# A change to a kernel

A Trainium2 kernel in raw Bass. Each change is traced through the code before it is run; then its result is given, and at the end why.

## The inputs

The reference program's inputs, by name, type and shape:

~~~text
x: float32 [4, 1024, 512]
ctx_1024: float32 [4, 64, 512]
mask_BxSxS2_bk0: bool [4, 1024, 64]
L0_attn_in_proj_w: float32 [2048, 512]
L0_attn_conv_w: float32 [1024, 128, 4]
L0_attn_conv_b: float32 [1024]
L0_attn_ln_g: float32 [1024]
L0_attn_ln_b: float32 [1024]
L0_attn_fc_w: float32 [512, 1024]
L0_attn_fc_b: float32 [512]
L0_attn_cproj_w: float32 [1024, 512]
L0_attn_cproj_b: float32 [1024]
L0_attn_out_w: float32 [512, 1024]
L0_xattn_Wq: float32 [512, 512]
L0_xattn_bq: float32 [512]
L0_xattn_Wk: float32 [512, 512]
L0_xattn_bk: float32 [512]
L0_xattn_Wv: float32 [512, 512]
L0_xattn_bv: float32 [512]
L0_xattn_Wo: float32 [512, 512]
L0_xattn_bo: float32 [512]
L0_ffn_Wg: float32 [512, 8]
L0_ffn_We: float32 [512, 512]
L0_ffn_be: float32 [512]
~~~

## The kernel

This version passes the check below. Parts that the changes do not touch are left out, as marked.

~~~python
from contextlib import ExitStack
import concourse.bass as bass
from concourse import mybir
ALU = mybir.AluOpType
ACT = mybir.ActivationFunctionType
AX = mybir.AxisListType
F32 = mybir.dt.float32
F16 = mybir.dt.float16
BF16 = mybir.dt.bfloat16
P = 128
B, S, D = 4, 1024, 512
I = 1024
MID = 512
TAPS, GROUPS = 4, 8
KEYS, HEADS = 64, 8
E = 8
CAP = B * S // E
EPS = 1e-5
TILE = 512
SUBS = TILE // P
HALVES = S // TILE
# ... lines 22 to 28 stand in the diff
BIG = 1e30
W_SCALE = 2.0 ** 8
LN_SCALE = 2.0 ** 8
P_SCALE = 2.0 ** 6
H_SCALE = 2.0 ** 7
MID_SCALE = 2.0 ** 6
W2_SCALE = H_SCALE * W_SCALE / MID_SCALE
# ... lines 36 to 40 left out
def at_least(eng, sem, value):
    if isinstance(value, int) and value <= 0:
        return
    eng.wait_ge(sem, value)
def product3(pe, out, chunks, start=True, stop=True):
    last = len(chunks) - 1
    for n, (l_hi, l_lo, r_hi, r_lo) in enumerate(chunks):
        pe.matmul(out, l_hi, r_hi, start=start and n == 0, stop=False)
        pe.matmul(out, l_hi, r_lo, start=False, stop=False)
        mm = pe.matmul(out, l_lo, r_hi, start=False, stop=stop and n == last)
    return mm
# ... lines 52 to 54 left out
):
    x_v = x.rearrange("b (h s p) d -> b h p s d", h=HALVES, p=P)
    x1_dram = nc.dram_tensor("x1_scratch", (B * HALVES, P, SUBS, D), F32).ap()
    out_v = out.rearrange("b (s p) d -> (b s) p d", p=P)
    m_dram = nc.dram_tensor("m_scratch", (B, P, 2, KD, HEADS * KEYS), F16).ap()
    vw_dram = nc.dram_tensor("vw_scratch", (B, P, 2, PAIRS, D), F16).ap()
    top = ExitStack()
    with top:
        def sem(name):
            return top.enter_context(nc.semaphore(name))
        def sb_in(stack):
            return lambda name, shape, dt=F32: stack.enter_context(nc.sbuf_tensor(name, shape, dt))
        bank = [top.enter_context(nc.psum_tensor(f"bank{n}", [P, 512], F32)) for n in range(8)]
# ... lines 68 to 77 left out
        xs = sb("xs", [P, HALVES, SUBS, D])
        xn = sb("xn", [P, SUBS, D])
# ... lines 80 to 83 left out
        in_w = sb("in_w", [P, 2, KD, 2 * I], F16)
        conv_fc_w = sb("conv_fc_w", [P, 2 * GROUPS * TAPS * P + 2 * KI * MID], F16)
        conv_w = conv_fc_w[:, 0:2 * GROUPS * TAPS * P].rearrange("p (t g k o) -> p t g k o", t=2, g=GROUPS, k=TAPS)
        fc_w = conv_fc_w[:, 2 * GROUPS * TAPS * P:].rearrange("p (t k n) -> p t k n", t=2, k=KI)
        m_w = in_w[:, :, :, :].rearrange("p t k n -> p (t k n)").rearrange(
            "p (b t k n) -> p b t k n", b=B, t=2, k=KD)
        vw_w = conv_fc_w[:, :].rearrange("p (b t k n) -> p b t k n", b=B, t=2, k=PAIRS)
        mid_stack = ExitStack()
        mb = sb_in(mid_stack)
        out_w = mb("out_w", [P, 2, KI, D], F16)
        w2 = mb("w2", [P, 2, KD, D], F16)
        fc_g_row = mb("fc_g_row", [P, MID])
# ... lines 96 to 101 stand in the diff
        bn_done, mv_done, va_done, rs_done = sem("bn_done"), sem("mv_done"), sem("va_done"), sem("rs_done")
        nm_done, nb_done = sem("nm_done"), sem("nb_done")
        xn_done = sem("xn_done")
        resid_done = sem("resid_done")
# ... lines 106 to 111 stand in the diff
        h_hi, h_lo, h_sq, h_sum, q_sum = sem("h_hi"), sem("h_lo"), sem("h_sq"), sem("h_sum"), sem("q_sum")
        stats_done = sem("stats_done")
        ln2_mneg, ln2_e2, ln2_msq, ln2_v, ln2_r = (sem("ln2_mneg"), sem("ln2_e2"), sem("ln2_msq"),
                                                   sem("ln2_v"), sem("ln2_r"))
        fc_done, t_done, u_done, silu_done = sem("fc_done"), sem("t_done"), sem("u_done"), sem("silu_done")
# ... lines 117 to 124 stand in the diff
            pe.wait_ge(xn_done, SUBS * t + s + 1)
            at_least(pe, xt_lo, SUBS * t + s)
            for k in range(KD):
                tr = pe.transpose(XT_B[:, k * P:(k + 1) * P], xn[:, s, k * P:(k + 1) * P], ident[:, :])
            tr.then_inc(xt_tr, 1)
        def xt_hi_part(act, t, s):
            act.wait_ge(xt_tr, SUBS * t + s + 1)
            at_least(act, ipg, GROUPS * t)
            act.activation(xT[:, 0, :, s * P:(s + 1) * P],
                           XT_B[:, :].rearrange("p (k n) -> p k n", k=KD), ACT.Copy)\
               .then_inc(xt_hi, 1)
        def normalise_x(act, t, half, s):
# ... lines 137 to 139 left out
            act.activation(xn[:, s, :], xs[:, half, s, :], ACT.Identity, bias=nb[:, s:s + 1],
                           scale=rs[:, s:s + 1]).then_inc(xn_done, 1)
# ... lines 142 to 145 left out
        def ln_var(dve, t):
            carry(dve, pad_dve[:, :], (bn_done, SUBS * t + SUBS), (xn_done, SUBS * t))
            for s in range(SUBS):
                ins = dve.bn_aggr(mv[:, s, :], bn[:, s, :])
# ... lines 150 to 154 left out
        def xt_lo_part(dve, t, s):
            dve.wait_ge(xt_hi, SUBS * t + s + 1)
            r = slice(s * P, (s + 1) * P)
            dve.tensor_tensor(xT[:, 1, :, r], XT_B[:, :].rearrange("p (k n) -> p k n", k=KD),
                              xT[:, 0, :, r], ALU.subtract).then_inc(xt_lo, 1)
# ... lines 160 to 165 left out
        def residual(pool, t, half):
            for s in range(SUBS):
                pool.wait_ge(xn_done, SUBS * t + s + 1)
                pool.tensor_tensor(xs[:, half, s, :], xs[:, half, s, :], out_b_row[:, :], ALU.add)\
# ... lines 170 to 198 stand in the diff
        p_job = sem("p_job")
        p_hi = sem("p_hi")
        p_evac = sem("p_evac")
# ... lines 202 to 207 stand in the diff
        K_JOB, V_JOB, HB_JOB, M_JOB = 0, KD, 2 * KD, 2 * KD + PAIRS
        VW_JOB = M_JOB + KD * PAIRS
        FC_B_JOB, FC_G_JOB, OUT_B_JOB = [VW_JOB + B * PAIRS + n for n in range(3)]
        W2_JOB = OUT_B_JOB + 1
        JOBS = W2_JOB + KD
        def job_bank(n):
# ... lines 214 to 225 stand in the diff
                return hi, lo, raw_conv[:, q * 2048:(q + 1) * 2048], W_SCALE
            if n < IN_PIECE:
                q = n - OUT_PIECE
# ... lines 229 to 235 stand in the diff
        def vw_out(n):
            return vw_stage[:, n % VW_SLOTS, :, :]
        def prep_over(eng):
            eng.wait_ge(p_evac, JOBS)
            eng.wait_ge(p_wlo, PIECES)
        def prep_sp(sp):
# ... lines 242 to 249 stand in the diff
                sp.dma_start(vec[:, 4 * KI + n * KD:4 * KI + (n + 1) * KD], v).then_inc(landed["small"], 16)
            sp.dma_start(ident[:, :], ident_in).then_inc(landed["small"], 16)
            sp.dma_start(tri_f, tri_in).then_inc(landed["small"], 16)
            sp.dma_start(prio[:, :], prio_in).then_inc(landed["small"], 16)
            sp.dma_start(masku[:, :, :], mask).then_inc(landed["small"], 16)
            sp.dma_start(fc_b_row[:, :], fc_b.partition_broadcast(P)).then_inc(landed["small"], 16)
# ... lines 256 to 262 stand in the diff
                sp.wait_ge(p_evac, M_JOB + PAIRS * (m + 1))
                for b in range(B):
                    sp.dma_start(m_dram[b, :, :, m, :], m_stage[m % 2][:, b, :, :]).then_inc(m_stored[m % 2], 16)
            out_raw = out_wT.rearrange(kn, p=P)
            for n in range(B * PAIRS):
                sp.wait_ge(p_evac, VW_JOB + n + 1)
                sp.dma_start(vw_dram[n // PAIRS, :, :, n % PAIRS, :], vw_out(n)).then_inc(vw_stored[n % VW_SLOTS], 16)
# ... lines 270 to 272 left out
                if n in (1, 7):
                    q = slice(0, KI // 2) if n == 1 else slice(KI // 2, KI)
                    sp.dma_start(raw_out[:, q, :], out_raw[:, q, :]).then_inc(landed["outw"], 16)
            sp.dma_start(xs[:, 0, :, :], x_v[0, 0]).then_inc(x_landed[0], 16)
# ... lines 277 to 287 stand in the diff
            pool.memset(vbd, 0.0).then_inc(p_const, 1)
            pool.memset(ones_b[:, :], 1.0).then_inc(p_const, 1)
# ... lines 290 to 295 stand in the diff
            def slot(n):
                at_least(pe, p_evac, n - 7)
# ... lines 298 to 305 stand in the diff
                    if k == KD - 1:
                        mm.then_inc(p_job, 1)
            pe.wait_ge(landed["wv"], 16)
            for m in range(KD):
                o = slot(V_JOB + m)[:, 0:B * KEYS]
                for k in range(KD):
                    mm = pe.matmul(o, wv_r[:, k, m * P:(m + 1) * P], ctx[:, k, :], start=(k == 0), stop=(k == KD - 1))
                mm.then_inc(p_job, 1)
            pe.wait_ge(p_evac, K_JOB + KD)
            for c in range(PAIRS):
                o = slot(HB_JOB + c)
                pe.matmul(o[:, :], bqv[:, c:c + 1].to_broadcast([P, P]), kbd[:, c, :, :].rearrange("p b n -> p (b n)"),
                          start=True, stop=True).then_inc(p_job, 1)
            pe.wait_ge(landed["wq"], 16)
            for m in range(KD):
                for c in range(PAIRS):
                    o = slot(M_JOB + PAIRS * m + c)
                    pe.matmul(o[:, :], wq_r[:, c, m * P:(m + 1) * P], kbd[:, c, :, :].rearrange("p b n -> p (b n)"),
                              start=True, stop=True).then_inc(p_job, 1)
            pe.wait_ge(landed["wo"], 16)
            pe.wait_ge(p_evac, V_JOB + KD)
            for b in range(B):
# ... lines 328 to 337 stand in the diff
            pe.wait_ge(p_wlo, FC_PIECE + FC_N)
            o = slot(FC_G_JOB)
            for k in range(KI):
                for q in range(2):
                    mm = pe.matmul(o[:, :], ones16[:, :], fc_w[:, q, k, :], start=(k + q == 0),
                                   stop=(k == KI - 1 and q == 1))
            mm.then_inc(p_job, 1)
            pe.wait_ge(p_vec, 5)
            pe.wait_ge(p_wlo, OUT_PIECE + OUT_N)
            product3(pe, slot(OUT_B_JOB)[:, :],
# ... lines 348 to 351 left out
            for m in range(KD):
                o = slot(W2_JOB + m)
                for k in range(KI):
                    if m == KD - 1 and k == KI // 2:
                        transpose_x(pe, 0, 2)
                    mm = pe.matmul(o[:, :], raw_cproj[:, k, m * P:(m + 1) * P], raw_out[:, k, :],
                                   start=(k == 0), stop=(k == KI - 1))
                mm.then_inc(p_job, 1)
# ... lines 360 to 364 left out
            transpose_x(pe, 0, 3)
            pe.wait_ge(p_whi, PIECES)
            pe.wait_ge(p_wlo, PIECES)
# ... lines 368 to 373 stand in the diff
                    n = PAIRS * m + c
                    act.wait_ge(p_job, M_JOB + n + 1)
                    if m < 2:
                        act.wait_ge(p_evac, V_JOB + KD)
                    else:
                        act.wait_ge(m_stored[m % 2], 16 * B)
# ... lines 380 to 386 stand in the diff
            for n in range(B * PAIRS):
                act.wait_ge(p_job, VW_JOB + n + 1)
                if n >= VW_SLOTS:
                    act.wait_ge(vw_stored[n % VW_SLOTS], 16 * (n // VW_SLOTS))
                act.activation(vw_out(n)[:, 0, :], job_bank(VW_JOB + n)[:, :],
                               ACT.Copy, scale=W_SCALE).then_inc(p_hi, 1)
                if n == 0:
# ... lines 394 to 403 stand in the diff
                act.wait_ge(vw_stored[n], 16 * B * PAIRS // VW_SLOTS)
            for m in range(KD):
# ... lines 406 to 419 stand in the diff
        def prep_dve(dve):
            def split(n):
                hi, lo, raw, scale = piece(n)
                dve.wait_ge(p_whi, n + 1)
                dve.scalar_tensor_tensor(lo, raw, scale, hi, ALU.mult, ALU.subtract).then_inc(p_wlo, 1)
            dve.memset(ones1[:, :], 1.0).then_inc(p_vec, 1)
            dve.wait_ge(landed["small"], 16 * SMALL)
            dve.tensor_scalar(g256[:, :], ln_gv, W_SCALE, None, ALU.mult).then_inc(p_vec, 1)
            dve.tensor_scalar(conv_bs[:, :], conv_bv, P_SCALE * W_SCALE, None, ALU.mult).then_inc(p_vec, 1)
            dve.tensor_copy(tri[:, :], tri_f).then_inc(p_vec, 1)
            for job, bd, bias, scale, const in ((K_JOB, kbd, bkv, 0.125 * W_SCALE, 1), (V_JOB, vbd, bvv, 1.0, 2)):
                dve.wait_ge(p_const, const)
                for m in range(KD):
                    dve.wait_ge(p_job, job + m + 1)
                    for q in range(2):
                        r = slice(64 * q, 64 * q + 64)
                        ins = dve.tensor_scalar(
# ... lines 437 to 439 left out
            for c in range(PAIRS):
                dve.wait_ge(p_job, HB_JOB + c + 1)
                dve.tensor_scalar(hbias[:, :, c * P:(c + 1) * P],
                                  job_bank(HB_JOB + c)[:, :].rearrange("p (b n) -> p b n", b=B),
                                  1.0 / W_SCALE, None, ALU.mult).then_inc(p_evac, 1)
            for m in range(KD):
                for c in range(PAIRS):
                    n = PAIRS * m + c
                    dve.wait_ge(p_hi, n + 1)
                    dve.tensor_tensor(m_out(n)[:, :, 1, :], job_bank(M_JOB + n)[:, :].rearrange("p (b n) -> p b n", b=B),
                                      m_out(n)[:, :, 0, :], ALU.subtract).then_inc(p_evac, 1)
                for k in (2 * m, 2 * m + 1):
                    split(FC_PIECE + k)
            for n in range(B * PAIRS):
# ... lines 454 to 460 stand in the diff
               .then_inc(p_vec, 1)
            for n in range(OUT_N):
                split(OUT_PIECE + n)
            dve.wait_ge(p_job, FC_B_JOB + 1)
            dve.tensor_tensor(fc_b_row[:, :], job_bank(FC_B_JOB)[:, :], fc_b_row[:, :], ALU.add).then_inc(p_evac, 1)
            dve.wait_ge(p_job, FC_G_JOB + 1)
            dve.tensor_scalar(fc_g_row[:, :], job_bank(FC_G_JOB)[:, :], H_SCALE, None, ALU.mult).then_inc(p_evac, 1)
# ... lines 468 to 473 left out
            for m in range(KD):
                if m >= 2:
                    xt_lo_part(dve, 0, m - 2)
                if m == KD - 1:
                    split(IN_PIECE + 2)
                    split(IN_PIECE + 3)
                    xt_lo_part(dve, 0, 2)
                dve.wait_ge(p_hi, (KD + B) * PAIRS + m + 1)
                dve.scalar_tensor_tensor(w2[:, 1, m, :], job_bank(W2_JOB + m)[:, :], W2_SCALE,
                                         w2[:, 0, m, :], ALU.mult, ALU.subtract).then_inc(p_evac, 1)
                if m == 1:
                    split(IN_PIECE)
                    split(IN_PIECE + 1)
            xt_lo_part(dve, 0, 3)
# ... lines 488 to 495 stand in the diff
        hsum = ab("hsum", [P, TILE])
        qsum = ab("qsum", [P, TILE])
        hT = ab("hT", [P, 2, KI, TILE], F16)
        mneg = ab("mneg", [P, SUBS])
        msq = ab("msq", [P, SUBS])
        e2 = ab("e2", [P, SUBS])
# ... lines 502 to 516 stand in the diff
            with sp.Fori(1, B - 1) as b:
                for half in range(HALVES):
                    tile(b, half, x_v[b + 1, half])
            tile(B - 1, 0, x1_dram[0])
            sp.wait_ge(ipg, TILES * GROUPS)
            sp.dma_start(m_w[:, 0], m_dram[0]).then_inc(m_landed[0], 16)
            sp.wait_ge(conv_done, TILES * GROUPS)
# ... lines 524 to 532 stand in the diff
                o = bank[1 if gate_half else 0]
                if g == 0:
                    at_least(pe, t_done, SUBS * t)
                    if not gate_half:
                        pe.wait_ge(xt_lo, SUBS * t + SUBS)
                elif gate_half:
# ... lines 539 to 562 stand in the diff
                    pe.wait_ge(h_done, GROUPS * t + GROUPS - 3 + s)
                r = slice(s * P, (s + 1) * P)
                for g in range(KI):
                    if s == 0:
                        pe.wait_ge(h_lo, GROUPS * t + g + 1)
                    mm = product3(pe, bank[s][:, :], [(hT[:, 0, g, r], hT[:, 1, g, r],
                                                       fc_w[:, 0, g, :], fc_w[:, 1, g, :])],
                                  start=(g == 0), stop=(g == KI - 1))
                mm.then_inc(fc_done, 1)
            def stats(t):
                pe.wait_ge(h_sum, GROUPS * t + GROUPS)
                pe.wait_ge(q_sum, GROUPS * t + GROUPS)
                for n, v in enumerate((hsum, qsum)):
                    for s in range(SUBS):
                        c = n * SUBS + s
                        mm = pe.matmul(ST_B[:, c:c + 1], v[:, s * P:(s + 1) * P], ones1[:, :],
                                       start=True, stop=True)
                mm.then_inc(stats_done, 1)
            def out_h(t, s):
# ... lines 582 to 586 left out
                mm = product3(pe, bank[OUT_BANK[s]][:, :],
# ... lines 588 to 639 left out
        def a_act(act):
            def mt_hi_part(t, s):
                act.wait_ge(mt_tr, SUBS * t + s + 1)
                at_least(act, out_done, SUBS * t + max(s - 1, 0))
                act.activation(mT[:, s % 2, 0, :, :], MT_B[:, :].rearrange("p (k n) -> p k n", k=KD),
                               ACT.Copy, scale=MID_SCALE).then_inc(mt_hi, 1)
# ... lines 646 to 652 stand in the diff
                    if g < GROUPS:
# ... lines 654 to 667 stand in the diff
                        act.activation(hT[:, 0, q, :], hh[:, q % 2, :], ACT.Copy,
                                       scale=H_SCALE / (P_SCALE * W_SCALE)).then_inc(h_hi, 1)
                        at_least(act, q_sum, GROUPS * t + max(q - 1, 0))
                        act.activation(sq[:, q % 2, :], hh[:, q % 2, :], ACT.Square,
                                       scale=1.0 / (P_SCALE * W_SCALE)).then_inc(h_sq, 1)
# ... lines 673 to 694 left out
        def a_dve(dve):
            def p_part(t, half, g):
                n = GROUPS * t + g + 1
# ... lines 698 to 723 stand in the diff
                                         hT[:, 0, g, :], ALU.mult, ALU.subtract).then_inc(h_lo, 1)
            def ln2_stats(t):
                dve.wait_ge(stats_done, t + 1)
                dve.tensor_scalar(mneg[:, :], ST_B[:, 0:SUBS], -1.0 / (P_SCALE * W_SCALE * I), None, ALU.mult)\
                   .then_inc(ln2_mneg, 1)
                dve.tensor_scalar(e2[:, :], ST_B[:, SUBS:2 * SUBS], FC_SQ / I, EPS * FC_SQ, ALU.mult, ALU.add)\
# ... lines 730 to 734 left out
                dve.wait_ge(ln2_e2, t + 1)
                dve.tensor_tensor(v2[:, :], e2[:, :], msq[:, :], ALU.subtract).then_inc(ln2_v, 1)
# ... lines 737 to 749 stand in the diff
                dve.scalar_tensor_tensor(mT[:, s % 2, 1, :, :], MT_B[:, :].rearrange("p (k n) -> p k n", k=KD),
                                         MID_SCALE, mT[:, s % 2, 0, :, :], ALU.mult, ALU.subtract)\
                   .then_inc(mt_lo, 1)
            def x1_part(t, half, s):
# ... lines 754 to 767 stand in the diff
                        ln_var(dve, t + 1)
                    if g >= 1:
# ... lines 770 to 848 left out
        bias = cb_("bias", [P, 2, HEADS, KEYS])
# ... lines 850 to 855 left out
        e8, den, rden = cb_("e8", [P, E]), cb_("den", [P, 1]), cb_("rden", [P, 1])
        kv, kept, gk, gf = cb_("kv", [P, E]), cb_("kept", [P, 1]), cb_("gk", [P, 1]), cb_("gf", [P, 1])
# ... lines 858 to 875 left out
                                                          sem("sub_done"), sem("ex_done"))
        su_done, ri_done, rw_done, pr_done, bo_done = (sem("su_done"), sem("ri_done"), sem("rw_done"),
# ... lines 878 to 887 stand in the diff
            return not isinstance(j, int) or 0 <= j < NSUB
        AHEAD = SUBS
# ... lines 890 to 902 left out
        def b_sp(sp):
            kn = "(k p) n -> p k n"
# ... lines 905 to 907 left out
            def step(b, k, j):
# ... lines 909 to 921 left out
        def b_pe(pe):
# ... lines 923 to 931 left out
            def step(b, k, j):
# ... lines 933 to 966 left out
                if real(w):
# ... lines 968 to 972 left out
                    at_least(pe, den_done, w)
                    product3(pe, R_B[:, 0:E], pairs(x3, wg_w, KD)).then_inc(r_done, 1)
                    at_least(pe, y_done, w)
                    product3(pe, WE_B[:, :], pairs(x3, we_w, KD)).then_inc(we_done, 1)
                    pe.wait_ge(oh_done, w + 1)
                    at_least(pe, kept_done, w)
                    pe.wait_ge(seen_done, w + 1)
                    pe.matmul(LOC_B[:, 0:E], tri[:, :], oh[:, :], start=True, stop=False)
# ... lines 981 to 989 stand in the diff
                act.wait_ge(w_landed["we"], 16)
                act.activation(we_w[:, 0, :, :], we_raw[:, :, :], ACT.Copy, scale=W_SCALE).then_inc(c_hi, 1)
                act.wait_ge(w_landed["wg"], 16)
                act.activation(wg_w[:, 0, :, :], wg_raw[:, :, :], ACT.Copy, scale=W_SCALE).then_inc(c_hi, 1)
            def normalise(n, q, src, xn, rs, nb, nb_done, tr, xn_done):
                act.wait_ge(nb_done, n + 1)
                at_least(act, tr, n - 1)
                act.activation(xn[:, q, :], src, ACT.Identity, bias=nb[:, q:q + 1], scale=rs[:, q:q + 1])\
# ... lines 998 to 1002 left out
            def step(b, k, j):
# ... lines 1004 to 1029 left out
        def b_pool(pool):
# ... lines 1031 to 1038 left out
            def step(b, k, j):
# ... lines 1040 to 1058 left out
                if real(s):
                    q = (k - S_AT) % 4
                    pool.wait_ge(rw_done, s + 1)
                    pool.tensor_tensor(ex[:, q, :, :], ex[:, q, :, :],
                                       rw[:, (k - S_AT) % 2, :].unsqueeze(2).to_broadcast([P, HEADS, KEYS]),
                                       ALU.mult).then_inc(pr_done, 1)
                if real(l):
# ... lines 1066 to 1068 left out
                        pool.wait_ge(xn_done, TILES * SUBS + l + 1)
                    r = xr[:, (k - LN2_AT) % RING, :]
                    pool.tensor_tensor(r, r, bo_row[:, :], ALU.add).then_inc(bo_done, 1)
# ... lines 1072 to 1078 stand in the diff
                    pool.wait_ge(y_done, w + 1)
                    r = xr[:, (k - WE_AT) % RING, :]
                    pool.tensor_tensor(r, r, gbe[:, :], ALU.add).then_inc(yb_done, 1)
            pool.wait_ge(c_mask, 1)
            pool.wait_ge(landed["small"], 16 * SMALL)
            steps(pool, step)
        def b_dve(dve):
            a_over(dve)
            dve.tensor_scalar(maskb[:, :, :], masku[:, :, :], BIG, -BIG, ALU.mult, ALU.add).then_inc(c_mask, 1)
            dve.memset(seen[:, :], 0.0).then_inc(seen_done, 1)
# ... lines 1089 to 1110 left out
            def step(b, k, j):
# ... lines 1112 to 1176 left out
                if real(w):
                    dve.wait_ge(den_done, w + 1)
                    dve.reciprocal(rden[:, :], den[:, :]).then_inc(rden_done, 1)
                    dve.wait_ge(loc_done, w + 1)
                    dve.scalar_tensor_tensor(kv[:, :], LOC_B[:, 0:E], float(CAP), oh[:, :], ALU.is_le, ALU.mult,
                                             accum_out=kept[:, :]).then_inc(kept_done, 1)
                    dve.tensor_tensor(seen[:, :], seen[:, :], oh[:, :], ALU.add).then_inc(seen_done, 1)
# ... lines 1184 to 1190 stand in the diff
                    dve.wait_ge(gk_done, w + 1)
                    r = xr[:, (k - WE_AT) % RING, :]
                    dve.scalar_tensor_tensor(r, WE_B[:, :], gk[:, :], r, ALU.mult, ALU.add).then_inc(y_done, 1)
            steps(dve, step)
# ... lines 1195 to 1221 left out
def kernel(**inputs):
# ... lines 1223 to 1229 left out
    conv = g["L0_attn_conv_w"].reshape(GROUPS, P, P, TAPS)
# ... lines 1231 to 1269 left out
~~~

## The check

Each version is built for the chip and then run in the instruction-level simulator with its race detector on. The run must end, and the outputs must be finite and agree with the reference within bounds. A version can fail by a data race, a semaphore race, a deadlock, NaN or inf, wrong values, a read of memory that it has not written, or a refusal by the build. The simulator fills memory that was never written with NaN and refuses most reads of bytes that still belong to an earlier tile.

## Change 1, to the kernel above

~~~diff
--- before.py
+++ after.py
@@ -22,7 +22,8 @@
 TILES = B * HALVES
 KD = D // P
 KI = I // P
-HALO = TAPS - 1
+HALF = TILE // 2
+HALO = TAPS // 2
 BSUBS = S // P
 NSUB = B * BSUBS
 PAIRS = HEADS // 2
@@ -96,6 +97,7 @@
         fc_b_row = mb("fc_b_row", [P, MID])
         out_b_row = mb("out_b_row", [P, D])
         conv_bs = mb("conv_bs", [P, GROUPS])
+        conv_d = mb("conv_d", [P, 2, GROUPS, TAPS // 2, P], F16)
         ones1 = mb("ones1", [P, 1])
         zero = mb("zero", [P, TILE])
         x_landed = [sem(f"x_landed{h}") for h in range(HALVES)]
@@ -106,6 +108,8 @@
         xt_tr, xt_hi, xt_lo = sem("xt_tr"), sem("xt_hi"), sem("xt_lo")
         iph, ipg = sem("iph"), sem("ipg")
         p_hi_done, p_lo_done, p_halo, p_ready = sem("p_hi_done"), sem("p_lo_done"), sem("p_halo"), sem("p_ready")
+        d_done, d_hi, d_lo = sem("d_done"), sem("d_hi"), sem("d_lo")
+        q2_done, o_done, eo_done = sem("q2_done"), sem("o_done"), sem("eo_done")
         gate_done = sem("gate_done")
         conv_done = sem("conv_done")
         h_done = sem("h_done")
@@ -117,8 +121,9 @@
         mt_tr, mt_hi, mt_lo = sem("mt_tr"), sem("mt_hi"), sem("mt_lo")
         h_used = sem("h_used")
         out_done, x1_done, x1_stored = sem("out_done"), sem("x1_done"), sem("x1_stored")
-        m_landed, vw_landed = [sem(f"m_landed{n}") for n in range(B)], [sem(f"vw_landed{n}") for n in range(B)]
+        m_landed, vw_landed = [[sem(f"{n}_landed_first"), sem(f"{n}_landed_rest")] for n in ("m", "vw")]
         OUT_BANK = [6, 7, 2, 3]
+        CONV_BANK = [(2, 3), (5, 6)]
         FC_SQ = (H_SCALE * W_SCALE) ** 2
         XT_B, MT_B, ST_B = bank[4], bank[5], bank[7]
         def transpose_x(pe, t, s):
@@ -170,29 +175,33 @@
                     .then_inc(resid_done, 1)
         prep = ExitStack()
         pb = sb_in(prep)
-        raw0 = pb("raw0", [P, KD * 2 * I])
+        raw0 = pb("raw0", [P, (KD - 1) * 2 * I])
         raw1 = pb("raw1", [P, 4 * KD * D])
-        kbd, vbd = [xs[:, h, :, :].rearrange("p c (b n) -> p c b n", b=B) for h in range(2)]
+        kbd = xs[:, 0, :, :].rearrange("p c (b n) -> p c b n", b=B)
+        vbd = w2[:, :, :, :].rearrange("p t k n -> p (t k n)").bitcast(F32).rearrange("p (c b n) -> p c b n", c=PAIRS, b=B)
+        raw2 = xs[:, 1, :, :].rearrange("p s d -> p (s d)")
         ctx = xn[:, 0:2, :].rearrange("p s d -> p (s d)").rearrange("p (k n) -> p k n", k=KD)
         VW_SLOTS = 4
         vw_stage = xT[:, :, :, :].rearrange("p t k n -> p (t k) n").rearrange("p (s t) n -> p s t n", s=VW_SLOTS)
         ones16 = pb("ones16", [P, P], F16)
+        raw_conv_d = xn[:, :, :].rearrange("p s d -> p (s d)")
         cb16 = pb("cb16", [P, 2, KI], F16)
         vec = pb("vec", [P, 4 * KI + 3 * KD])
         g256 = pb("g256", [P, KI])
         tri_f = xn[:, 2, 0:P]
         conv_bv, ln_gv, ln_bv, cproj_bv = [vec[:, n * KI:(n + 1) * KI] for n in range(4)]
         bqv, bkv, bvv = [vec[:, 4 * KI + n * KD:4 * KI + (n + 1) * KD] for n in range(3)]
-        raw_in = raw0[:, :].rearrange("p (k n) -> p k n", k=KD)
+        raw_in = [raw0[:, k * 2 * I:(k + 1) * 2 * I] for k in range(KD - 1)] + [raw2]
         raw_conv = raw0[:, 0:GROUPS * TAPS * P]
-        raw_fc = raw0[:, KD * I:2 * KD * I].rearrange("p (k n) -> p k n", k=KI)
+        raw_fc_half = [r.rearrange("p (k n) -> p k n", n=MID) for r in (raw0[:, GROUPS * TAPS * P:], raw2)]
+        raw_fc = [raw_fc_half[k // (KI // 2)][:, k % (KI // 2), :] for k in range(KI)]
         wk_r, wv_r, wq_r, wo_r = [raw1[:, n * KD * D:(n + 1) * KD * D].rearrange("p (k n) -> p k n", k=KD)
                                   for n in range(4)]
         m_stage = [raw1[:, n * KD * D:(n + 1) * KD * D].bitcast(F16).rearrange(
             "p (b t n) -> p b t n", b=B, t=2) for n in range(2)]
         raw_out = raw1[:, 0:KI * D].rearrange("p (k n) -> p k n", k=KI)
         raw_cproj = raw1[:, KI * D:2 * KI * D].rearrange("p (k n) -> p k n", k=KI)
-        names = ["small", "ctx0", "ctx1", "wk0", "wk1", "wv", "wq", "wo", "in0", "in1", "conv", "fc", "outw", "cproj"]
+        names = ["small", "k0", "k1", "wv", "wq", "wo", "in", "conv", "fc", "outw", "cproj"]
         landed = {n: sem(f"landed_{n}") for n in names}
         SMALL = 13
         p_const = sem("p_const")
@@ -202,6 +211,7 @@
         p_whi = sem("p_whi")
         p_wlo = sem("p_wlo")
         p_vec = sem("p_vec")
+        p_dif = sem("p_dif")
         p_cb = sem("p_cb")
         m_stored = [sem(f"m_stored{n}") for n in range(2)]
         vw_stored = [sem(f"vw_stored{n}") for n in range(VW_SLOTS)]
@@ -214,12 +224,17 @@
             return bank[(n - JOBS) % 8]
         IN_N, CONV_N, FC_N, OUT_N = KD, 2, KI, 2
         FC_PIECE, CONV_PIECE = 0, FC_N
-        OUT_PIECE, IN_PIECE = FC_N + CONV_N, FC_N + CONV_N + OUT_N
+        CONV_D_PIECE = FC_N + CONV_N
+        OUT_PIECE = CONV_D_PIECE + 1
+        IN_PIECE = OUT_PIECE + OUT_N
         PIECES = IN_PIECE + IN_N
         def piece(n):
             if n < CONV_PIECE:
                 k = n
-                return fc_w[:, 0, k, :], fc_w[:, 1, k, :], raw_fc[:, k, :], g256[:, k:k + 1]
+                return fc_w[:, 0, k, :], fc_w[:, 1, k, :], raw_fc[k], g256[:, k:k + 1]
+            if n == CONV_D_PIECE:
+                hi, lo = [conv_d[:, t, :, :, :].rearrange("p g k o -> p (g k o)") for t in range(2)]
+                return hi, lo, raw_conv_d, W_SCALE
             if n < OUT_PIECE:
                 q = n - CONV_PIECE
                 hi, lo = [conv_w[:, t, 4 * q:4 * q + 4, :, :].rearrange("p g k o -> p (g k o)") for t in range(2)]
@@ -229,7 +244,7 @@
                 hi, lo = [out_w[:, t, 4 * q:4 * q + 4, :].rearrange("p k n -> p (k n)") for t in range(2)]
                 return hi, lo, raw_out[:, 4 * q:4 * q + 4, :].rearrange("p k n -> p (k n)"), W_SCALE
             k = n - IN_PIECE
-            return in_w[:, 0, k, :], in_w[:, 1, k, :], raw_in[:, k, :], W_SCALE
+            return in_w[:, 0, k, :], in_w[:, 1, k, :], raw_in[k], W_SCALE
         def m_out(n):
             m, c = n // PAIRS, n % PAIRS
             return m_stage[m % 2][:, :, :, c * P:(c + 1) * P]
@@ -242,8 +257,8 @@
             kn = "(k p) n -> p k n"
             for n in range(2):
                 q = slice(2 * n, 2 * n + 2)
-                sp.dma_start(ctx[:, q, :], ctxT.rearrange(kn, p=P)[:, q, :]).then_inc(landed[f"ctx{n}"], 16)
-                sp.dma_start(wk_r[:, q, :], Wk.rearrange(kn, p=P)[:, q, :]).then_inc(landed[f"wk{n}"], 16)
+                sp.dma_start(ctx[:, q, :], ctxT.rearrange(kn, p=P)[:, q, :]).then_inc(landed[f"k{n}"], 16)
+                sp.dma_start(wk_r[:, q, :], Wk.rearrange(kn, p=P)[:, q, :]).then_inc(landed[f"k{n}"], 16)
             for n, v in enumerate([conv_b, ln_g, ln_b, cproj_b]):
                 sp.dma_start(vec[:, n * KI:(n + 1) * KI], v).then_inc(landed["small"], 16)
             for n, v in enumerate([bq, bk, bv]):
@@ -256,7 +271,9 @@
             sp.dma_start(bo_row[:, :], bo.partition_broadcast(P)).then_inc(landed["small"], 16)
             sp.dma_start(wv_r, Wv.rearrange(kn, p=P)).then_inc(landed["wv"], 16)
             sp.dma_start(wq_r, WqT.rearrange(kn, p=P)).then_inc(landed["wq"], 16)
-            sp.dma_start(raw_fc, fc_wT.rearrange(kn, p=P)).then_inc(landed["fc"], 16)
+            for h in range(2):
+                q = slice(h * KI // 2, (h + 1) * KI // 2)
+                sp.dma_start(raw_fc_half[h], fc_wT.rearrange(kn, p=P)[:, q, :]).then_inc(landed["fc"], 16)
             sp.dma_start(wo_r, Wo.rearrange(kn, p=P)).then_inc(landed["wo"], 16)
             sp.dma_start(raw_conv, conv_wT).then_inc(landed["conv"], 16)
             for m in range(KD):
@@ -277,11 +294,11 @@
             sp.dma_start(raw_cproj, cproj_w.rearrange(kn, p=P)).then_inc(landed["cproj"], 16)
             sp.wait_ge(p_whi, OUT_PIECE)
             sp.wait_ge(p_wlo, OUT_PIECE)
-            in_v = in_wT.rearrange(kn, p=P)
-            for n in range(2):
-                if n == 1:
-                    sp.wait_ge(p_job, FC_B_JOB + 1)
-                sp.dma_start(raw_in[:, 2 * n:2 * n + 2, :], in_v[:, 2 * n:2 * n + 2, :]).then_inc(landed[f"in{n}"], 16)
+            sp.wait_ge(p_job, FC_B_JOB + 1)
+            for k in range(KD):
+                sp.dma_start(raw_in[k], in_wT[k * P:(k + 1) * P, :]).then_inc(landed["in"], 16)
+            sp.wait_ge(p_whi, PIECES)
+            sp.wait_ge(p_wlo, PIECES)
             sp.dma_start(xs[:, 1, :, :], x_v[0, 1]).then_inc(x_landed[1], 16)
         def prep_pool(pool):
             pool.memset(kbd, 0.0).then_inc(p_const, 1)
@@ -290,6 +307,12 @@
             pool.memset(mhalf[:, :], -0.5).then_inc(p_const, 1)
             pool.memset(zero[:, :], 0.0).then_inc(p_const, 1)
             pool.memset(ones16[:, :], 1.0).then_inc(p_const, 1)
+            pool.wait_ge(landed["conv"], 16)
+            pool.wait_ge(p_job, V_JOB + KD)
+            pool.wait_ge(p_vec, 4)
+            taps = raw_conv.rearrange("p (g q o) -> p g q o", q=2, o=P)
+            pool.tensor_tensor(raw_conv_d.rearrange("p (g o) -> p g o", o=P), taps[:, :, 0, :], taps[:, :, 1, :],
+                               ALU.subtract).then_inc(p_dif, 1)
             pool.wait_ge(p_const, 6)
             ln_factors(pool, 0)
         def prep_pe(pe):
@@ -298,8 +321,7 @@
                 return job_bank(n)
             for k in range(KD):
                 if k % 2 == 0:
-                    pe.wait_ge(landed[f"ctx{k // 2}"], 16)
-                    pe.wait_ge(landed[f"wk{k // 2}"], 16)
+                    pe.wait_ge(landed[f"k{k // 2}"], 32)
                 for m in range(KD):
                     mm = pe.matmul(slot(K_JOB + m)[:, 0:B * KEYS], wk_r[:, k, m * P:(m + 1) * P], ctx[:, k, :],
                                    start=(k == 0), stop=(k == KD - 1))
@@ -328,10 +350,10 @@
                 for c in range(PAIRS):
                     o = slot(VW_JOB + PAIRS * b + c)
                     pe.matmul(o[:, :], vbd[:, c, b, :], wo_r[:, c, :], start=True, stop=True).then_inc(p_job, 1)
-            pe.wait_ge(landed["fc"], 16)
+            pe.wait_ge(landed["fc"], 32)
             o = slot(FC_B_JOB)
             for k in range(KI):
-                mm = pe.matmul(o[:, :], ln_bv[:, k:k + 1].to_broadcast([P, P]), raw_fc[:, k, :],
+                mm = pe.matmul(o[:, :], ln_bv[:, k:k + 1].to_broadcast([P, P]), raw_fc[k],
                                start=(k == 0), stop=(k == KI - 1))
             mm.then_inc(p_job, 1)
             pe.wait_ge(p_const, 6)
@@ -368,6 +390,8 @@
         def prep_act(act):
             def split(n):
                 hi, lo, raw, scale = piece(n)
+                if n == IN_PIECE:
+                    act.wait_ge(landed["in"], 16 * KD)
                 act.activation(hi, raw, ACT.Copy, scale=scale).then_inc(p_whi, 1)
             for m in range(KD):
                 for c in range(PAIRS):
@@ -380,7 +404,7 @@
                     act.activation(m_out(n)[:, :, 0, :], job_bank(M_JOB + n)[:, :].rearrange("p (b n) -> p b n", b=B),
                                    ACT.Copy).then_inc(p_hi, 1)
                 if m == 0:
-                    act.wait_ge(landed["fc"], 16)
+                    act.wait_ge(landed["fc"], 32)
                     act.wait_ge(p_vec, 2)
                 for k in (2 * m, 2 * m + 1):
                     split(FC_PIECE + k)
@@ -394,10 +418,14 @@
                     act.wait_ge(landed["conv"], 16)
                 if n in (0, 4):
                     split(CONV_PIECE + n // 4)
+                if n == 8:
+                    act.wait_ge(p_dif, 1)
+                    split(CONV_D_PIECE)
             act.activation(cb16[:, 0, :], cproj_bv, ACT.Copy, scale=W_SCALE).then_inc(p_cb, 1)
             act.wait_ge(landed["outw"], 32)
             for n in range(OUT_N):
                 split(OUT_PIECE + n)
+            act.wait_ge(p_wlo, OUT_PIECE)
             for s in range(SUBS):
                 normalise_x(act, 0, 0, s)
             for n in range(VW_SLOTS):
@@ -406,14 +434,12 @@
                 if m >= 2:
                     xt_hi_part(act, 0, m - 2)
                 if m == KD - 1:
-                    act.wait_ge(landed["in1"], 16)
                     split(IN_PIECE + 2)
                     split(IN_PIECE + 3)
                     xt_hi_part(act, 0, 2)
                 act.wait_ge(p_job, W2_JOB + m + 1)
                 act.activation(w2[:, 0, m, :], job_bank(W2_JOB + m)[:, :], ACT.Copy, scale=W2_SCALE).then_inc(p_hi, 1)
                 if m == 1:
-                    act.wait_ge(landed["in0"], 16)
                     split(IN_PIECE)
                     split(IN_PIECE + 1)
             xt_hi_part(act, 0, 3)
@@ -454,7 +480,7 @@
                 dve.wait_ge(p_hi, KD * PAIRS + n + 1)
                 dve.scalar_tensor_tensor(vw_out(n)[:, 1, :], job_bank(VW_JOB + n)[:, :], W_SCALE,
                                          vw_out(n)[:, 0, :], ALU.mult, ALU.subtract).then_inc(p_evac, 1)
-                if n in (0, 4):
+                if n in (0, 4, 8):
                     split(CONV_PIECE + n // 4)
             dve.wait_ge(p_cb, 1)
             dve.scalar_tensor_tensor(cb16[:, 1, :], cproj_bv, W_SCALE, cb16[:, 0, :], ALU.mult, ALU.subtract)\
@@ -488,8 +514,10 @@
         prep.close()
         pha = ExitStack()
         ab = sb_in(pha)
-        pp = ab("pp", [P, 2, 2, HALO + TILE + 1], F16)
-        tails = ab("tails", [P, GROUPS, 2, HALO], F16)
+        cv = ab("cv", [P, 2, 2 * 3, HALO + HALF], F16)
+        tails = ab("tails", [P, GROUPS, 2 * 3, HALO], F16)
+        dif = ab("dif", [P, HALF])
+        q2b = ab("q2b", [P, HALF])
         gate = ab("gate", [P, 2, TILE])
         hh = ab("hh", [P, 2, TILE])
         sq = ab("sq", [P, 2, TILE])
@@ -502,15 +530,14 @@
         v2 = ab("v2", [P, SUBS])
         r2 = ab("r2", [P, SUBS])
         tb = ab("tb", [P, 2, MID])
-        ub = ab("ub", [P, 2, MID])
         mm_s = ab("mm_s", [P, SUBS, MID])
         mT = ab("mT", [P, 2, 2, KD, P], F16)
-        x1o = ab("x1o", [P, SUBS, D])
         def a_sp(sp):
             def tile(b, half, rows):
                 t = HALVES * b + half
                 sp.wait_ge(x1_done, SUBS * t + SUBS)
-                sp.dma_start(x1_dram[t], x1o[:, :, :]).then_inc(x1_stored, 16)
+                sp.dma_start(x1_dram[t], xs[:, half, :, :]).then_inc(x1_stored, 16)
+                sp.wait_ge(x1_stored, 16 * t + 16)
                 sp.dma_start(xs[:, half, :, :], rows).then_inc(x_landed[half], 16)
             for half in range(HALVES):
                 tile(0, half, x_v[1, half])
@@ -524,9 +551,9 @@
             for n in range(B):
                 if n == B // 2:
                     sp.wait_ge(fc_done, TILES * SUBS)
-                sp.dma_start(vw_w[:, n], vw_dram[n]).then_inc(vw_landed[n], 16)
+                sp.dma_start(vw_w[:, n], vw_dram[n]).then_inc(vw_landed[min(n, 1)], 16)
                 if n + 1 < B:
-                    sp.dma_start(m_w[:, n + 1], m_dram[n + 1]).then_inc(m_landed[n + 1], 16)
+                    sp.dma_start(m_w[:, n + 1], m_dram[n + 1]).then_inc(m_landed[1], 16)
             tile(B - 1, 1, x1_dram[1])
         def a_pe(pe):
             def in_proj(t, g, gate_half):
@@ -539,24 +566,30 @@
                     pe.wait_ge(gate_done, GROUPS * t + g)
                 else:
                     pe.wait_ge(p_lo_done, GROUPS * t + g)
+                    pe.wait_ge(d_done, GROUPS * t + g)
                 c = (I if gate_half else 0) + g * P
                 product3(pe, o[:, :], [(in_w[:, 0, k, c:c + P], in_w[:, 1, k, c:c + P],
                                         xT[:, 0, k, :], xT[:, 1, k, :]) for k in range(KD)])\
                     .then_inc(ipg if gate_half else iph, 1)
             def conv(t, g):
-                o = bank[2 + g % 2]
+                q23, q1 = bank[CONV_BANK[g % 2][0]], bank[CONV_BANK[g % 2][1]]
                 if g < 2:
                     at_least(pe, x1_done, SUBS * t)
                 else:
                     pe.wait_ge(h_done, GROUPS * t + g - 1)
                 pe.wait_ge(p_halo, GROUPS * t + g + 1)
                 pe.wait_ge(p_ready, GROUPS * t + g + 1)
-                product3(pe, o[:, :], [(conv_w[:, 0, g, k, :], conv_w[:, 1, g, k, :],
-                                        pp[:, g % 2, 0, k:k + TILE], pp[:, g % 2, 1, k:k + TILE])
-                                       for k in range(TAPS)]).then_inc(conv_done, 1)
+                def taps(w, k0, step, row, c0, n):
+                    return [(w[:, 0, g, k0 + step * i, :], w[:, 1, g, k0 + step * i, :],
+                             cv[:, g % 2, row, c0 + i:c0 + i + n], cv[:, g % 2, 3 + row, c0 + i:c0 + i + n])
+                            for i in range(2)]
+                product3(pe, q1[:, 0:HALF + 1], taps(conv_w, 0, 2, 1, 0, HALF + 1))
+                product3(pe, q23[:, 0:HALF], taps(conv_w, 1, 2, 0, 1, HALF))
+                product3(pe, q23[:, HALF:TILE], taps(conv_d, 0, 1, 2, 1, HALF)).then_inc(conv_done, 1)
             def fc(t, s):
                 if s == 0:
                     pe.wait_ge(p_lo_done, GROUPS * t + GROUPS)
+                    pe.wait_ge(d_done, GROUPS * t + GROUPS)
                 elif s == 1:
                     pe.wait_ge(gate_done, GROUPS * t + GROUPS)
                 else:
@@ -646,7 +679,7 @@
             def silu_m(t, s):
                 act.wait_ge(u_done, SUBS * t + s + 1)
                 at_least(act, mt_tr, SUBS * t)
-                act.activation(mm_s[:, s, :], ub[:, s % 2, :], ACT.Silu).then_inc(silu_done, 1)
+                act.activation(mm_s[:, s, :], tb[:, s % 2, :], ACT.Silu).then_inc(silu_done, 1)
             def tile(b, half):
                 t = HALVES * b + half
                 for g in range(GROUPS + 1):
@@ -654,14 +687,25 @@
                         before = GROUPS * t + max(g - 1, 0)
                         act.wait_ge(iph, GROUPS * t + g + 1)
                         at_least(act, conv_done, before)
-                        act.activation(pp[:, g % 2, 0, HALO:HALO + TILE], bank[0][:, :], ACT.Copy,
-                                       scale=P_SCALE / (W_SCALE * LN_SCALE)).then_inc(p_hi_done, 1)
+                        act.activation(cv[:, g % 2, 0:2, HALO:HALO + HALF],
+                                       bank[0][:, :].rearrange("p (i q) -> p q i", q=2), ACT.Copy,
+                                       scale=P_SCALE / (W_SCALE * LN_SCALE))
+                        at_least(act, d_lo, GROUPS * t + g)
+                        act.activation(dif[:, :], bank[0][:, :].rearrange("p (i q) -> p q i", q=2)[:, 1, :],
+                                       ACT.Copy).then_inc(p_hi_done, 1)
                         act.wait_ge(ipg, GROUPS * t + g + 1)
                         at_least(act, h_done, before)
                         act.activation(gate[:, g % 2, :], bank[1][:, :], ACT.Silu,
                                        scale=1.0 / (W_SCALE * LN_SCALE)).then_inc(gate_done, 1)
+                        act.wait_ge(d_done, GROUPS * t + g + 1)
+                        act.activation(cv[:, g % 2, 2, HALO:HALO + HALF], dif[:, :], ACT.Copy,
+                                       scale=P_SCALE / (W_SCALE * LN_SCALE)).then_inc(d_hi, 1)
                     if g >= 1:
                         q = g - 1
+                        act.wait_ge(conv_done, GROUPS * t + q + 1)
+                        at_least(act, o_done, GROUPS * t + q)
+                        act.activation(q2b[:, :], bank[CONV_BANK[q % 2][0]][:, 0:HALF], ACT.Identity,
+                                       bias=conv_bs[:, q:q + 1], scale=1.0).then_inc(q2_done, 1)
                         act.wait_ge(h_done, GROUPS * t + q + 1)
                         if q == 0:
                             at_least(act, h_used, t)
@@ -698,26 +742,45 @@
                 sl = g % 2
                 at_least(dve, conv_done, GROUPS * t + max(g - 1, 0))
                 if half == 0:
-                    dve.memset(pp[:, sl, :, 0:HALO], 0.0).then_inc(p_halo, 1)
+                    dve.memset(cv[:, sl, :, 0:HALO], 0.0).then_inc(p_halo, 1)
                 else:
-                    dve.tensor_copy(pp[:, sl, :, 0:HALO], tails[:, g, :, :]).then_inc(p_halo, 1)
+                    dve.tensor_copy(cv[:, sl, :, 0:HALO], tails[:, g, :, :]).then_inc(p_halo, 1)
                 dve.wait_ge(p_hi_done, n)
-                dve.scalar_tensor_tensor(pp[:, sl, 1, HALO:HALO + TILE], bank[0][:, :],
-                                         P_SCALE / (W_SCALE * LN_SCALE), pp[:, sl, 0, HALO:HALO + TILE],
-                                         ALU.mult, ALU.subtract).then_inc(p_lo_done, 1)
+                tokens = bank[0][:, :].rearrange("p (i q) -> p q i", q=2)
+                dve.tensor_tensor(dif[:, :], tokens[:, 0, :], dif[:, :], ALU.subtract).then_inc(d_done, 1)
+                for q in range(2):
+                    ins = dve.scalar_tensor_tensor(cv[:, sl, 3 + q, HALO:HALO + HALF], tokens[:, q, :],
+                                                   P_SCALE / (W_SCALE * LN_SCALE), cv[:, sl, q, HALO:HALO + HALF],
+                                                   ALU.mult, ALU.subtract)
+                ins.then_inc(p_lo_done, 1)
+            def d_part(t, g):
+                n = GROUPS * t + g + 1
+                sl = g % 2
+                dve.wait_ge(d_hi, n)
+                dve.scalar_tensor_tensor(cv[:, sl, 5, HALO:HALO + HALF], dif[:, :], P_SCALE / (W_SCALE * LN_SCALE),
+                                         cv[:, sl, 2, HALO:HALO + HALF], ALU.mult, ALU.subtract).then_inc(d_lo, 1)
+                dve.wait_ge(d_lo, n)
                 dve.wait_ge(p_lo_done, n)
                 dve.wait_ge(p_halo, n)
-                dve.tensor_copy(tails[:, g, :, :], pp[:, sl, :, TILE:TILE + HALO]).then_inc(p_ready, 1)
+                dve.tensor_copy(tails[:, g, :, :], cv[:, sl, :, HALF:HALF + HALO]).then_inc(p_ready, 1)
             def h_part(t, g):
                 n = GROUPS * t + g + 1
                 before = GROUPS * t + max(g - 1, 0)
+                q23, q1 = bank[CONV_BANK[g % 2][0]], bank[CONV_BANK[g % 2][1]]
                 dve.wait_ge(conv_done, n)
-                dve.wait_ge(gate_done, n)
+                dve.wait_ge(q2_done, n)
                 at_least(dve, h_hi, before)
                 at_least(dve, h_sq, before)
                 at_least(dve, h_sum, before)
-                dve.scalar_tensor_tensor(hh[:, g % 2, :], bank[2 + g % 2][:, :], conv_bs[:, g:g + 1],
-                                         gate[:, g % 2, :], ALU.add, ALU.mult).then_inc(h_done, 1)
+                at_least(dve, h_lo, before)
+                eo = hh[:, g % 2, :].rearrange("p (i q) -> p q i", q=2)
+                dve.tensor_tensor(eo[:, 0, :], q1[:, 0:HALF], q2b[:, :], ALU.add)
+                dve.tensor_tensor(eo[:, 1, :], q1[:, 1:HALF + 1], q2b[:, :], ALU.add).then_inc(o_done, 1)
+                dve.wait_ge(o_done, n)
+                dve.tensor_tensor(eo[:, 1, :], q23[:, HALF:TILE], eo[:, 1, :], ALU.add).then_inc(eo_done, 1)
+                dve.wait_ge(gate_done, n)
+                dve.wait_ge(eo_done, n)
+                dve.tensor_tensor(hh[:, g % 2, :], hh[:, g % 2, :], gate[:, g % 2, :], ALU.mult).then_inc(h_done, 1)
             def h_lo_part(t, g):
                 dve.wait_ge(h_hi, GROUPS * t + g + 1)
                 dve.scalar_tensor_tensor(hT[:, 1, g, :], hh[:, g % 2, :], H_SCALE / (P_SCALE * W_SCALE),
@@ -737,13 +800,13 @@
             def tu(t, s):
                 n = SUBS * t + s + 1
                 dve.wait_ge(fc_done, n)
+                at_least(dve, silu_done, SUBS * t + max(s - 1, 0))
                 dve.scalar_tensor_tensor(tb[:, s % 2, :], fc_g_row[:, :], mneg[:, s:s + 1], bank[s][:, :],
                                          ALU.mult, ALU.add).then_inc(t_done, 1)
                 if s == 0:
                     dve.wait_ge(ln2_r, t + 1)
                 dve.wait_ge(t_done, n)
-                at_least(dve, silu_done, SUBS * t + max(s - 1, 0))
-                dve.scalar_tensor_tensor(ub[:, s % 2, :], tb[:, s % 2, :], r2[:, s:s + 1], fc_b_row[:, :],
+                dve.scalar_tensor_tensor(tb[:, s % 2, :], tb[:, s % 2, :], r2[:, s:s + 1], fc_b_row[:, :],
                                          ALU.mult, ALU.add).then_inc(u_done, 1)
             def mt_lo_part(t, s):
                 dve.wait_ge(mt_hi, SUBS * t + s + 1)
@@ -754,14 +817,14 @@
                 dve.wait_ge(out_done, SUBS * t + s + 1)
                 if s == 0:
                     dve.wait_ge(resid_done, SUBS * t + SUBS)
-                    at_least(dve, x1_stored, 16 * t)
-                dve.scalar_tensor_tensor(x1o[:, s, :], bank[OUT_BANK[s]][:, :], 1.0 / (H_SCALE * W_SCALE),
+                dve.scalar_tensor_tensor(xs[:, half, s, :], bank[OUT_BANK[s]][:, :], 1.0 / (H_SCALE * W_SCALE),
                                          xs[:, half, s, :], ALU.mult, ALU.add).then_inc(x1_done, 1)
             def tile(b, half):
                 t = HALVES * b + half
                 for g in range(GROUPS + 1):
                     if g < GROUPS:
                         p_part(t, half, g)
+                        d_part(t, g)
                     if 2 <= g < 2 + SUBS:
                         ln_stats(dve, t + 1, 1 - half, g - 2, b + half)
                     if g == 2 + SUBS:
@@ -878,10 +941,10 @@
                                                        sem("pr_done"), sem("bo_done"))
         x2_done, lm_done, nl_done, eqp_done, pm_done, oh_done = (sem("x2_done"), sem("lm_done"), sem("nl_done"),
                                                                  sem("eqp_done"), sem("pm_done"), sem("oh_done"))
-        seen_done, den_done, rden_done, kept_done, gk_done, y_done, gate_f, gbe_done, yb_done = (sem("seen_done"), sem("den_done"),
+        seen_done, den_done, rden_done, kept_done, gk_done, y_done, gbe_done, yb_done = (sem("seen_done"), sem("den_done"),
                                                                       sem("rden_done"), sem("kept_done"),
-                                                                      sem("gk_done"), sem("y_done"), sem("gate_f"),
-    sem("gbe_done"), sem("yb_done"))
+                                                                      sem("gk_done"), sem("y_done"),
+                                                                      sem("gbe_done"), sem("yb_done"))
         LN2_AT, T2_AT, S_AT, PV_AT, WE_AT = 2, 3, 4, 6, 7
         STEPS_TAIL = WE_AT
         def real(j):
@@ -981,9 +1044,8 @@
                     pe.matmul(LOC_B[:, 0:E], ones_b[:, :], seen[:, :], start=False, stop=True)\
                       .then_inc(loc_done, 1)
             def all_loaded(pe):
-                for n in range(1, B):
-                    pe.wait_ge(m_landed[n], 16)
-                    pe.wait_ge(vw_landed[n], 16)
+                pe.wait_ge(m_landed[1], 16 * (B - 1))
+                pe.wait_ge(vw_landed[1], 16 * (B - 1))
             steps(pe, step, all_loaded)
         def b_act(act):
             def split_weights():
@@ -1072,7 +1134,7 @@
                 if real(w):
                     if isinstance(b, int) and w == 0:
                         pool.wait_ge(w_landed["be"], 16)
-                    pool.wait_ge(gate_f, w + 1)
+                    pool.wait_ge(gk_done, w + 1)
                     at_least(pool, yb_done, w)
                     pool.tensor_tensor(gbe[:, :], be_row[:, :], gf[:, :].to_broadcast([P, D]), ALU.mult).then_inc(gbe_done, 1)
                     pool.wait_ge(gbe_done, w + 1)
@@ -1184,7 +1246,7 @@
                     dve.wait_ge(kept_done, w + 1)
                     dve.wait_ge(rden_done, w + 1)
                     at_least(dve, gbe_done, w)
-                    dve.tensor_tensor(gf[:, :], kept[:, :], rden[:, :], ALU.mult).then_inc(gate_f, 1)
+                    dve.tensor_tensor(gf[:, :], kept[:, :], rden[:, :], ALU.mult)
                     dve.scalar_tensor_tensor(gk[:, :], kept[:, :], S_SCALE, rden[:, :], ALU.mult, ALU.mult)\
                        .then_inc(gk_done, 1)
                     dve.wait_ge(we_done, w + 1)
~~~

### Trace

1. Hunks in order.
 - Constants: HALF=256, HALO 3→2.
 - `conv_d` is added to mid. New semaphores are d_done, d_hi, d_lo, q2_done, o_done, eo_done and p_dif. m/vw_landed shrink to two each, and `CONV_BANK` is (2,3),(5,6).
 - Prep buffers: raw0 shrinks, vbd moves to w2, raw2 is xs[:,1], and raw_conv_d is xn.
 - Pieces: CONV_D_PIECE=10, OUT_PIECE=11, IN_PIECE=13, PIECES=17.
 - DMAs: fc is split in two and in_w in four, with merged semaphores.
 - Pool gains a subtract. ACT and DVE gain split(10) at n=8.
 - Phase A: cv/tails/dif/q2b replace pp; ub and x1o are removed; conv, p_part, h_part, tu and x1_part are rewritten.
 - Phase B: landed waits are merged and gate_f is removed.

2. Space. Prep: raw0 loses 8192 B and conv_d is 2*8*2*128*2 = 8192 B, so net 0. Phase A: cv 6192 against pp 4128, tails +96, dif and q2b +2048, conv_d +8192, ub -4096, x1o -8192. The net is +112 B. The full total cannot be formed from the printed lines. Semaphores: +7, then landed names -3, landed pairs -4 and gate_f -1, net -1.

3. Does the arithmetic hold? The old y[t] is sum w[k]x[t-3+k]. With A=w[0],w[2], B=w[1],w[3], and e, o the even and odd tokens, y[2i]=A·o[i-2+j]+B·e[i-1+j] and y[2i+1]=A·e[i-1+j]+B·o[i-1+j].
 - Column c of cv is index c-2. q1 uses row 1 from column 0, so q1[i]=A·o[i-2+j]. The B term uses row 0 from column 1.
 - The third product is (A-B)(e-o). Adding q1[i+1] and q2 leaves A·e+B·o, as needed.
 - q1 reads up to column 257, and the width is 258.
 - Pool's `taps[:, :, 0, :]` minus `taps[:, :, 1, :]` is w[2j]-w[2j+1]. dif is tokens 0 minus tokens 1, which is e-o.
 - The bias enters once through q2b in each output. The signs and rows agree.

4. Does the second start=True in q23 destroy its first half? The first group is finished by then. The Trainium skill's PSUM page says `first_mm` clears bits and not data over the bank, so columns 0:256 keep their sums. Nothing accumulates onto them later.

5. Prep overlays. raw_conv_d overwrites ctx and tri_f. Pool waits `p_job` V_JOB+KD = 8, so all ctx matmuls are done, and `p_vec` 4, which is the tri copy. ACT reads it after `p_dif` 1, and DVE reads it after p_whi 11. `normalise_x` writes xn only after `act.wait_ge(p_wlo, OUT_PIECE)` = 11, which includes piece 10. DVE reaches piece 10 at n=8, and that needs only p_hi already issued by ACT, so there is no cycle.

6. vbd as fp32 over w2: 4096 f16 = 2048 fp32 = 4*4*128. PE reads it in the VW jobs. ACT first writes w2 after `p_job` W2_JOB+1, a later job on PE, whose matmuls complete in order. This overlay closes.

7. raw2: the second fc half is 4*512 = 2048 and fits. The in_w loads wait p_whi 11, p_wlo 11 and FC_B_JOB+1, which covers the ACT, DVE and PE readers of fc. Pool's read of raw_conv precedes p_dif, hence p_whi 11. Then xs[:,1] takes x_v[0,1] only after both counts reach 17. Merged semaphores are waited at full totals: k0/k1 at 32, fc at 32, in at 64, m/vw rest at 48. No partial count is used in the printed lines.

8. cv slots. ACT at g waits conv_done 8t+g-1. For g=0 and 1 that is 8t, for g=5 it is 8t+4 (conv of g=3 done), and for g=7 it is 8t+6. DVE's tail copy of the old slot posts p_ready, which that conv waited for. The hi rows come under p_hi_done, whose increment sits on the next ACT instruction of a strict FIFO. Row 2 is under d_hi, row 5 under d_lo (waited by DVE before p_ready), rows 3 and 4 under p_lo_done, and the halo under p_halo. conv waits p_ready.

9. dif: ACT writes it after d_lo 8t+g. DVE subtracts after p_hi_done, ACT reads after d_done, and DVE reads after d_hi. Bank 0's next writer waits both p_lo_done and d_done, and fc s=0 does too. Every hand-over has a wait.

10. Could d_part stop the pipeline? DVE at g waits d_hi, which lies behind ACT's ipg 8t+g+1 and h_done 8t+g-1. DVE issued h_part(g-2) one iteration earlier. PE must issue gate in_proj(g) before conv(g). PE's tile order is left out; the loops to GROUPS+1 with q=g-1 are consistent with conv one group behind, but do not prove it.

11. PSUM sharing. ACT reads bank 2 or 5 for q2b after conv_done, and DVE touches the pair only after q2_done, so the two engines do not meet. Conv g+2 waits h_done of g. fc s=2 needs h_done 8t+7 (g=6, banks 2,3), and s=3 needs 8t+8.
 Is bank 5, which is MT_B, safe? The transposes follow fc, which waited h_lo of all eight groups and hence g=7's reads. The next tile's conv g=1 waits x1_done 4t, after all MT_B and bank 6 reads. Closed both ways.

12. h_part: q2b is rewritten after o_done 8t+q, incremented on the second of its two readers. The adds are separated by waits on o_done and eo_done, and the last one by gate_done. hh reuse waits h_hi, h_sq, h_sum and h_lo. Each add takes one PSUM input, which is legal for VectorE.

13. tu in place: the silu_done wait moved ahead of the first write of tb. For s=2 it is 4t+1, so silu of s=0 has read slot 0. ACT's silu for s=0 needs only u_done 4t+1 and older transposes.

14. x1 in place: resid_done 4t+4 precedes the overwrite. SP stores after x1_done, waits x1_stored 16t+16, then loads new rows. At t=7 that is 128. That wait also orders the DRAM read of x1_dram[0] and [1].

15. gf has no increment, but gk_done sits on the next DVE instruction of a FIFO engine, and pool waits gk_done w+1. The unpack counts are 8 and 8.

16. Weighing: no printed line yields a fault. The riskiest new accesses are conv's banks 5 and 6 beside MT_B and the output bank, closed by `at_least(pe, x1_done, SUBS * t)` and the h_lo waits in fc. What remains open is the unseen PE order and the space total. The forecast is a pass.

Verdict before the run: it passes the check (chance of passing: 80 in 100).

### Result

The version passed the check.

## Why change 1 passed

A near version deadlocked:

~~~text
DeadlockException: Deadlock detected!
simulate(): machine quiescent with 51 timeline(s) still parked — deadlock:
  core 0 I-10978: parked on SemWait { wait: SyncWait { sync_type: semaphore, id: 171, ant_name: Some("p_vec"), wait_mode: sem_ge_imm, wait_value: Some(5), wait_reg: None }, receive_overhead_ns: 35 }
  core 0 I-118: parked on SemWait { wait: SyncWait { sync_type: semaphore, id: 168, ant_name: Some("p_evac"), wait_mode: sem_ge_imm, wait_value: Some(38), wait_reg: None }, receive_overhead_ns: 0 }
[cut]
~~~

From that version to this one:

~~~diff
--- before.py
+++ after.py
@@ -310,5 +310,5 @@
             pool.wait_ge(landed["conv"], 16)
             pool.wait_ge(p_job, V_JOB + KD)
-            pool.wait_ge(p_vec, 5)
+            pool.wait_ge(p_vec, 4)
             taps = raw_conv.rearrange("p (g q o) -> p g q o", q=2, o=P)
             pool.tensor_tensor(raw_conv_d.rearrange("p (g o) -> p g o", o=P), taps[:, :, 0, :], taps[:, :, 1, :],
~~~

The easiest place to break was Pool's new `p_dif` chain. ACT waits `act.wait_ge(p_dif, 1)` at n == 8 before `split(CONV_D_PIECE)`. DVE's split of piece 10 waits p_whi 11, which that ACT split supplies. Before its `p_dif` increment Pool therefore may not wait on anything DVE posts after its own n == 8 split.

The printed lines of `prep_dve` increment p_vec in this order: `ones1`, `g256`, `conv_bs` and `tri` (1 to 4), all before the VW loop. The low half of `cb16` (5) comes after that loop. `pool.wait_ge(p_vec, 4)` is thus met early, and it also covers DVE's read of `tri_f`, which lies in the xn bytes that Pool overwrites.

The near version waited for 5, which closed a cycle: Pool on p_vec 5, DVE on p_whi 11, ACT on p_dif. The message shows a wait on p_vec 5. That is likely Pool's, because PE's own p_vec 5 wait follows `slot(FC_G_JOB)`, which needs p_evac 38. The other wait shown is p_evac 38. VW_JOB is 28, so the VW evacuation n = 8 brings p_evac to 37 and DVE then stops in its split. 38 belongs either to SP's store n = 9 or to PE's slot 45; the message does not say which.

The rule is the code's: a wait must not need an increment that comes later behind its own result.

On a chip. No chip run of this version is shown, and a pass in the simulator leaves that open.

The trace in hindsight. Step 5 decided it: it names "`p_vec` 4, which is the tri copy". Its argument for "no cycle" is thin. It covers how DVE reaches n=8, but not that ACT's wait on p_dif, and so Pool's p_vec value, must be met before p_whi 11.

Step 12 is false in "The adds are separated by waits on o_done and eo_done". The first two adds have no wait between them; they write different columns and need none.

Step 16 ranked banks 5 and 6 riskiest and left out the Pool chain.

Step 10 rested on left-out PE and DVE order, and step 2 could not form the space total. The pass settles both for the build and the simulator.

To carry over. When a new producer is put between engines that run ordered setup loops, count which increment each of its wait values means, and check that this increment is issued before the consumer that waits for the producer's result.
